# A change to a kernel

A Trainium2 kernel in Tile. Each change is traced through the code before it is run; then its result is given, and at the end why.

## The inputs

The reference program's inputs, by name, type and shape:

~~~text
L0_attn_x: float32 [8, 512, 256]
L0_attn_qkv_w: float32 [768, 256]
L0_attn_qkv_b: float32 [768]
L0_attn_w1w: float32 [64, 256]
L0_attn_w2w: float32 [64, 256]
L0_attn_r1w: float32 [64, 256]
L0_attn_r2w: float32 [64, 256]
L0_attn_memv_w: float32 [256, 256]
L0_attn_memv_b: float32 [256]
L0_attn_memg_w: float32 [16, 256]
L0_attn_memg_b: float32 [16]
L0_attn_mem_scale: float32 [16]
L0_attn_iter_mix: float32 []
L0_attn_out_w: float32 [256, 256]
L0_attn_out_b: float32 [256]
L0_attn_decay_logits: float32 [16]
L0_ffn_w1: float32 [4, 256, 1024]
L0_ffn_b1: float32 [4, 1024]
L0_ffn_w2: float32 [4, 1024, 256]
L0_ffn_b2: float32 [4, 256]
L0_ffn_wr: float32 [256, 4]
L0_ffn_br: float32 [4]
~~~

## The kernel

This version passes the check below. Parts that the changes do not touch are left out, as marked.

~~~python
from contextlib import ExitStack
import concourse.bass as bass
import concourse.tile as tile
from concourse import mybir
from concourse._compat import with_exitstack
from concourse.bass_types import dram_disjoint_views
from concourse.masks import make_identity
F32 = mybir.dt.float32
F32R = mybir.dt.float32r
BF16 = mybir.dt.bfloat16
I32 = mybir.dt.int32
AF = mybir.ActivationFunctionType
ALU = mybir.AluOpType
AX = mybir.AxisListType
PSUM = bass.MemoryType.PSUM
DRAM = bass.MemoryType.DRAM
P = 128
B, T, D, H, DH = 8, 512, 256, 16, 16
NC = T // P
KD = D // P
E, HID = 4, 1024
KH = HID // P
NL = 6
LN_EPS = 1e-5
BIG = 1e30
HUGE = 3e38
LEAST = -87.0
SCALE = DH**-0.5
NST = 4
ROW = 3 * DH
MAXROW = P - 2
VW = 32
GT = 256
ZONE = B * T + GT
G = 2 * B * T // GT + E - 1
IDLE = E * ZONE
RW = 264
R_GATE, R_ID = D, D + E
R_G, R_S, R_R, R_A, R_N = 0, 16, 32, 36, 37
L_W1, L_R1, L_W2, L_R2, L_G, L_U, L_N = 0, 96, 192, 288, 384, 400, 496
def f32(ap):
    return ap.bitcast(F32)
# ... lines 43 to 64 left out
    dbg=None,
):
    nc = tc.nc
    ET = mybir.EngineType
    keep = ctx.enter_context(tc.tile_pool(name="keep", bufs=1))
    ident = keep.tile([P, P], F32, name="ident")
    make_identity(nc, ident)
    neghalf = keep.tile([P, NC], F32, name="neghalf")
    nc.gpsimd.memset(neghalf, -0.5)
    dram = ctx.enter_context(tc.tile_pool(name="dram", bufs=1, space=DRAM))
    lists = nc.dram_tensor("lists", (IDLE + GT, RW), F32, kind="Internal").ap()
    ways = dram_disjoint_views(lists, 2 * B * NC + E + 1)
    acc = nc.dram_tensor("acc", (B * T + GT, D), F32, kind="Internal").ap()
    bgd = dram.tile([E, P, 2, KH], F32, name="bgd")
    ends = keep.tile([P, E], F32, name="ends")
    for e in range(E):
        nc.vector.memset(ends[:, e : e + 1], float(e * ZONE))
    with ExitStack() as sa:
        cons = sa.enter_context(tc.tile_pool(name="cons", bufs=1))
        sp_ = ExitStack()
        early = sp_.enter_context(tc.tile_pool(name="early", bufs=1, side="right"))
        px = sa.enter_context(tc.tile_pool(name="px", bufs=4))
        dr = sa.enter_context(tc.tile_pool(name="dr", bufs=2, space=DRAM))
        ps_mm = sa.enter_context(tc.tile_pool(name="ps_mm", bufs=3, space=PSUM))
        ps_s = sa.enter_context(tc.tile_pool(name="ps_s", bufs=2, space=PSUM))
        ps_t = sa.enter_context(tc.tile_pool(name="ps_t", bufs=2, space=PSUM))
        ps_o = sa.enter_context(tc.tile_pool(name="ps_o", bufs=1, space=PSUM))
        def mm(name):
            return ps_mm.tile([P, 512], F32, tag="mm", name=name)
        xs = {}
        su = ExitStack()
        p1 = p2 = su.enter_context(tc.tile_pool(name="su", bufs=2, side="right"))
        def load_x(b):
            xs[b] = px.tile([P, NC, RW], F32, tag="x", name=f"x{b}")
            nc.sync.dma_start(
                out=xs[b][:, :, :D], in_=x[b * T : (b + 1) * T, :].rearrange("(c p) d -> p c d", p=P)
            )
        def by_rows(src):
            return src.rearrange("(k p) m -> p k m", p=P)
        def split_weight(src, n, name, eng, st=None, pool=early):
            if st is None:
                st = p2.tile([P, KD, 512], F32, tag="wst", name=f"{name}_st")
                nc.sync.dma_start(out=st[:, :, :n], in_=by_rows(src))
            hi = pool.tile([P, KD, n], F32R, name=f"{name}_hi")
            lo = pool.tile([P, KD, n], F32R, name=f"{name}_lo")
            nc.scalar.copy(hi, st[:, :, :n])
            eng.tensor_tensor(lo, st[:, :, :n], f32(hi), ALU.subtract)
            return hi, lo
        load_x(0)
        wqk_s = split_weight(wqk, 2 * D, "wqk", nc.vector)
        qkb_sb = early.tile([P, 4], F32, name="qkb_sb")
        nc.sync.dma_start(out=qkb_sb, in_=qkb)
        dl = cons.tile([H, 1], F32, name="dl")
        nc.sync.dma_start(out=dl, in_=decay)
        rowb = cons.tile([P, R_N], F32, name="rowb")
        nc.sync.dma_start(out=rowb, in_=rows.to_broadcast([P, R_N]))
        wof = p1.tile([P, KD, D], F32, tag="wof", name="wof")
        nc.sync.dma_start(out=wof, in_=by_rows(wo))
        wme = p1.tile([P, KD, D], F32, tag="wme", name="wme")
        nc.sync.dma_start(out=wme, in_=by_rows(wm))
        st = p2.tile([P, KD, 512], F32, tag="wst", name="wvm_st")
# ... lines 126 to 137 left out
        wr_sb = cons.tile([P, KD, E], F32, name="wr_sb")
        nc.sync.dma_start(out=wr_sb, in_=wr.rearrange("(k p) m -> p k m", p=P))
        b1g = keep.tile([P, E, 2, KH], F32, name="b1g")
        nc.sync.dma_start(out=b1g[:, :, 0, :], in_=b1.rearrange("p (e k) -> p e k", e=E))
        gel = keep.tile([P, E, KH], F32, name="gel")
# ... lines 143 to 145 left out
        vb_sb = cons.tile([P, KD], F32, name="vb_sb")
        nc.sync.dma_start(out=vb_sb, in_=vb)
        causal = cons.tile([P, T], BF16, name="causal")
# ... lines 149 to 158 left out
        ones = cons.tile([P, P], F32, name="ones")
        nc.gpsimd.memset(ones, 1.0)
        before = cons.tile([P, P], F32, name="before")
# ... lines 162 to 170 left out
        before_b = cons.tile([P, P], BF16, name="before_b")
        nc.gpsimd.tensor_copy(before_b, before)
        ones_b = cons.tile([P, P], BF16, name="ones_b")
        nc.gpsimd.memset(ones_b, 1.0)
        lower = cons.tile([P, E, E], F32, name="lower")
# ... lines 176 to 178 left out
        qst = [cons.tile([P, 2, 2, T], F32R, name=f"qst{i}") for i in range(NST)]
        kst = [cons.tile([P, 2, T], F32R, name=f"kst{i}") for i in range(NST)]
# ... lines 181 to 183 left out
        vps = [cons.tile([P, NC, H, VW], F32, name=f"vp{i}") for i in range(2)]
# ... lines 185 to 187 left out
        mbr = early.tile([2, D], F32R, name="mbr")
        mbs = p1.tile([1, 2, D], F32R, name="mbs")
        mbf = p1.tile([1, D], F32, name="mbf")
        mb_sb = p1.tile([P, KD], F32, tag="mb_sb", name="mb_sb")
# ... lines 192 to 203 left out
        one2 = early.tile([2, P], F32R, name="one2")
        nc.vector.tensor_copy(one2, ones[0:2, :])
        cvec = cons.tile([P, D], F32, name="cvec")
        obb = p1.tile([P, D], F32, tag="obb", name="obb")
        nc.sync.dma_start(out=obb, in_=ob.to_broadcast([P, D]))
        vbb = p1.tile([P, KD, P], F32, tag="vbb", name="vbb")
# ... lines 210 to 215 left out
        al = cons.tile([P, 2], F32, name="al")
# ... lines 217 to 221 left out
        dec = early.tile([P, 2, NC, H], F32, name="dec")
        base = cons.tile([H, 2], F32, name="base")
# ... lines 224 to 230 left out
        for i in range(2):
            pw = p1.tile([H, T], F32, tag=f"pw{i}", name=f"pw{i}")
# ... lines 233 to 250 left out
        nc.vector.tensor_copy(dec.rearrange("p i c h -> p (i c h)"), dps[:, : 2 * NC * H])
        def three(ps, lhs, rhs, more=False):
            n = 3 * KD
            i = 0
            for k in range(KD):
                for a, w in ((0, 0), (0, 1), (1, 0)):
                    nc.tensor.matmul(
                        ps, lhsT=lhs(a, k), rhs=rhs(w, k),
                        start=(i == 0), stop=(i == n - 1 and not more),
                    )
                    i += 1
        su.close()
        p1 = sa.enter_context(tc.tile_pool(name="p1", bufs=1))
        p2 = sa.enter_context(tc.tile_pool(name="p2", bufs=2))
        e1 = sp_.enter_context(tc.tile_pool(name="e1", bufs=1, side="right"))
        e2 = sp_.enter_context(tc.tile_pool(name="e2", bufs=2, side="right"))
        pm = sp_.enter_context(tc.tile_pool(name="pm", bufs=4, side="right"))
        po = sa.enter_context(tc.tile_pool(name="po", bufs=5))
        mems, scrs, xsps, vals = {}, {}, {}, {}
        def stack(b, g):
            at = (4 * b + g) % NST
            for r in range(2):
                rows_ = slice(64 * r, 64 * r + ROW)
                heads = slice(g % 2 * 4 + r, g % 2 * 4 + r + 3, 2)
                for dst, m in ((qst[at][rows_, :, r, :], g // 2), (kst[at][rows_], 2 + g // 2)):
                    nc.sync.dma_start(
                        out=f32(dst), in_=scrs[b, m][heads].rearrange("p k t -> k p t")
                    )
        def project(b):
            xb = xs[b][:, :, :D]
            xsp = xsps[b] = e1.tile([P, 2, KD, T], F32R, tag="xsp", name=f"xsp{b}")
# ... lines 282 to 289 left out
                def post(cc=cc, tp=tp):
                    cols = slice(cc * 2 * P, (cc + 1) * 2 * P)
                    tpv = tp.rearrange("p (k t) -> p k t", k=KD)
                    nc.scalar.copy(xsp[:, 0, :, cols], tpv)
                    nc.vector.tensor_tensor(
                        xsp[:, 1, :, cols], tpv, f32(xsp[:, 0, :, cols]), ALU.subtract
                    )
                yield post
            for half in range(2):
                for m in (half, 2 + half):
# ... lines 300 to 305 left out
                    def post(m=m, ps=ps):
                        sp = e2.tile([P, 2, T], F32R, tag="qksp", name=f"qksp{b}_{m}")
                        nc.scalar.activation(
                            sp[:, 0, :], ps, AF.Identity, bias=qkb_sb[:, m : m + 1]
                        )
                        nc.vector.scalar_tensor_tensor(
                            sp[:, 1, :], ps, qkb_sb[:, m : m + 1], f32(sp[:, 0, :]),
                            ALU.add, ALU.subtract,
                        )
                        scr = dr.tile([8, ROW, T], F32, tag=f"scr{m}", name=f"scr{b}_{m}")
                        for i, a in enumerate((0, 0, 1) if m < 2 else (0, 1, 0)):
                            nc.sync.dma_start(
                                out=scr[:, i * DH : (i + 1) * DH, :], in_=f32(sp[:, a, :])
                            )
                        scrs[b, m] = scr
                        c = (m % 2) * 2 + m // 2
                        nc.gpsimd.tensor_tensor(xb[:, c, :], xb[:, c, :], cvec, ALU.add)
                    yield post
        def lines(b):
            xsp = xsps[b]
            pl = e1.tile([P, NC, L_N], F32, tag="pl", name=f"pl{b}")
            for c in range(NC):
# ... lines 328 to 333 left out
                def post(c=c, ps=ps):
                    nc.scalar.copy(pl[:, c, L_R1:], ps[:, : L_N - L_R1])
                    if c < NC - 1:
                        return
                    nc.gpsimd.memset(pl[0:1, 0, L_W1:L_R1], 0.0)
                    nc.sync.dma_start(
                        out=pl[1:P, :, L_W1:L_R1], in_=pl[0 : P - 1, :, L_U:]
                    )
                    nc.sync.dma_start(
                        out=pl[0:1, 1:NC, L_W1:L_R1], in_=pl[P - 1 : P, 0 : NC - 1, L_U:]
                    )
                    arg = vals[b, "arg"] = e2.tile([P, 2, NC, H], F32, tag="arg", name=f"arg{b}")
                    nc.vector.tensor_tensor(
                        arg[:, 1], pl[:, :, L_G:L_U],
                        rowb[:, R_G : R_G + H].unsqueeze(1).to_broadcast([P, NC, H]), ALU.add,
                    )
                vals[b, "pl"] = pl
                yield post
        def remember(b):
# ... lines 353 to 355 left out
            G = 2 * H
            t1 = e1.tile([P, NC, G, NL], F32, tag="t1", name=f"t1_{b}")
            t2 = e1.tile([P, NC, G, NL], F32, tag="t2", name=f"t2_{b}")
# ... lines 359 to 374 left out
            lw = e1.tile([P, NC, H, NL], F32, tag="lw", name=f"lw{b}")
            lr = e1.tile([P, NC, H, NL], F32, tag="lr", name=f"lr{b}")
# ... lines 377 to 385 left out
            rn = e1.tile([P, 2, NC * H], F32, tag="rn", name=f"rn{b}")
            NO = H * NL * NL
            for i, ln in enumerate((lw, lr)):
                sq = e2.tile([P, NO], F32, tag="ou", name=f"sq{b}_{i}")
# ... lines 390 to 399 left out
            sw = e1.tile([P, NC, H], F32, tag="sw", name=f"sw{b}")
# ... lines 401 to 404 left out
            lws_lrd = e1.tile(both, F32, tag="t1", name=f"lws_lrd{b}")
            lws, lrd = lws_lrd[:, 0], lws_lrd[:, 1]
            rdm_mix = e1.tile(both, F32, tag="t2", name=f"rdm_mix{b}")
# ... lines 408 to 410 left out
            def outer(c):
                ous[c] = ou = e2.tile([P, NO], F32, tag="ou", name=f"ou{b}_{c}")
                mat = [P, H, NL, NL]
                pool.tensor_tensor(
                    ou.rearrange("p (h i j) -> p h i j", h=H, i=NL),
                    lws[:, c].unsqueeze(3).to_broadcast(mat),
                    lw[:, c].unsqueeze(2).to_broadcast(mat),
                    ALU.mult,
                )
# ... lines 420 to 424 left out
            for c in range(NC):
                ou = ous.pop(c)
                for hf in range(2):
# ... lines 428 to 441 left out
                    if (c, hf) == (1, 0):
                        new = e1.tile([P, NO], F32, tag="run", name=f"run{b}")
# ... lines 444 to 448 left out
                    def post(c=c, hf=hf, ps=ps):
                        pv = ps[:, : NO // 2].rearrange("p (h i j) -> p h i j", h=H // 2, i=NL)
                        hs = slice(hf * (H // 2), (hf + 1) * (H // 2))
                        nc.vector.tensor_tensor(
                            pv, pv,
                            lrd[:, c, hs, :].unsqueeze(2).to_broadcast([P, H // 2, NL, NL]),
                            ALU.mult,
                        )
                        nc.vector.tensor_reduce(rdm[:, c, hs, :], pv, AX.X, ALU.add)
# ... lines 458 to 479 left out
            sg = e1.tile(each, F32, tag="sg", name=f"sg{b}")
            nc.vector.tensor_tensor(sg, arg[:, 0], arg[:, 1], ALU.mult)
            nc.vector.reciprocal(sg, sg)
            gated = e2.tile([P, NC], F32, tag="gated", name=f"gated{b}")
# ... lines 484 to 494 left out
        def values(b):
            xsp = xsps.pop(b)
            vp = vps[b % 2]
            for c in range(NC):
# ... lines 499 to 506 left out
                def post(c=c, ps=ps):
                    nc.scalar.copy(
                        vp[:, c, :, 0:DH], ps[:, :D].rearrange("p (h d) -> p h d", d=DH)
                    )
                    mems[b, c] = pm.tile([P, D], F32, tag="mem", name=f"mem{b}_{c}")
                    nc.scalar.copy(mems[b, c], ps[:, D:])
                yield post
        lows = {}
        def scores(b, h):
            at, p, r = (4 * b + h // 4) % NST, h % 4 // 2, h % 2
            if h % 4 == 0:
                lows[b, h // 4] = p2.tile([P, 4, NC], F32, tag="low", name=f"low{b}_{h // 4}")
            low = lows[b, h // 4]
            for blocks in (((0, 2 * P), (1, 2 * P)), ((2, 3 * P),), ((3, T),)):
                ps = ps_s.tile([P, T], F32, tag="s", name=f"s{b}_{h}_{blocks[0][0]}")
                for i, (c, w) in enumerate(blocks):
                    nc.tensor.matmul(
                        ps[:, i * w : (i + 1) * w],
                        lhsT=qst[at][:MAXROW, p, r, c * P : (c + 1) * P],
                        rhs=kst[at][:MAXROW, p, :w],
                        start=True, stop=True,
                    )
                for i, (c, w) in enumerate(blocks):
                    n = (c + 1) * P
                    junk = p2.tile([P, T], BF16, tag="junk", name=f"junk{b}_{h}_{c}")
                    nc.vector.tensor_tensor_reduce(
                        out=junk[:, :n], in0=ps[:, i * w : i * w + n], in1=causal[:, T - n :],
                        scale=-1.0, scalar=HUGE, op0=ALU.add, op1=ALU.min,
                        accum_out=low[:, h % 4, c : c + 1],
                    )
                yield
        def greatest(b, g):
            at = (4 * b + g) % NST
            low = lows.pop((b, g))
            ls = p2.tile([P, 4, 2, NC], F32R, tag="ls", name=f"ls{b}_{g}")
# ... lines 542 to 548 left out
            def post():
                lt = p2.tile([32, P], F32R, tag="lt", name=f"lt{b}_{g}")
                nc.scalar.copy(lt, tp[:32, :P])
                for j in range(4):
                    nc.sync.dma_start(
                        out=f32(qst[at][MAXROW:, j // 2, j % 2, :]),
                        in_=f32(lt[8 * j : 8 * j + 8, :]),
                    )
            yield post
        outs = {}
        SHARE = (((0, 0),), ((3, 3 * P), (1, 0)), ((2, 0),))
        BANKS = [(i, heads) for i in range(2) for heads in ((0,), (1,), (2,), (3,))]
        BANKS += [(2, (0, 2)), (2, (1, 3))]
        def weigh(b, g):
            at = (4 * b + g) % NST
            pts = {}
            def bank(i, heads):
                w = T if i < 2 else 2 * P
                if heads[0] == 0:
                    pts[i] = p2.tile([P, 4, w], F32, tag=f"pt{w}", name=f"pt{b}_{g}_{i}")
                st = ps_t.tile([P, T], F32, tag="t", name=f"st{b}_{g}_{i}_{heads[0]}")
                for k, j in enumerate(heads):
                    for kc, at0 in SHARE[i]:
                        p, r = j // 2, j % 2
                        n = max(T - kc * P, 2 * P)
                        end = k * w + at0 + T - kc * P
                        nc.tensor.matmul(
                            st[:, end - n : end],
                            lhsT=kst[at][:, p, kc * P : (kc + 1) * P],
                            rhs=qst[at][:, p, r, T - n :],
                            start=True, stop=True,
                        )
                nc.scalar.activation(
                    pts[i][:, heads[0] :: 2, :w][:, : len(heads)],
                    st.rearrange("p (j q) -> p j q", q=w),
                    AF.Exp, scale=SCALE,
                )
                if (i, heads) in ((0, (3,)), (1, (3,)), (2, (1, 3))):
                    for _, at0 in SHARE[i]:
                        diag = pts[i][:, :, at0 : at0 + P]
                        nc.gpsimd.affine_select(
                            out=diag, in_=diag, compare_op=ALU.is_ge, fill=0.0,
                            base=0, pattern=[[0, 4], [1, P]], channel_multiplier=-1,
                        )
            def sums(i):
                if i == 0:
                    outs[b, g, "ps"] = ps_o.tile([P, T], F32, tag="o", name=f"o{b}_{g}")
                o = outs[b, g, "ps"]
                for kc, at0 in SHARE[i]:
                    for j in range(4):
                        nc.tensor.matmul(
                            o[32 * j : 32 * j + VW, kc * P :],
                            lhsT=vps[b % 2][:, kc, 4 * g + j, :],
                            rhs=pts[i][:, j, at0 : at0 + T - kc * P],
                            start=(i == 0), stop=(i == 2),
                            tile_position=(0, 32 * j),
                        )
                if i == 2:
                    outs[b, g] = po.tile([P, T], F32, tag="oT", name=f"oT{b}_{g}")
                    nc.scalar.copy(outs[b, g], outs.pop((b, g, "ps")))
            return bank, sums
        def post(b):
            row = xs[b]
            y = row[:, :, :D]
            st = p2.tile([P, NC, 6], F32, tag="ln_st", name=f"ln_st{b}")
            mv = p2.tile([P, NC, 2], F32, tag="ln_mv", name=f"ln_mv{b}")
            so, ss = {}, {}
            def turn(c):
                tp = mm(f"otp{b}_{c}")
                for g in range(4):
                    nc.tensor.transpose(
                        tp[:, g * P : (g + 1) * P], outs[b, g][:, c * P : (c + 1) * P], ident
                    )
                def after():
                    tv = tp.rearrange("p (h w) -> p h w", w=VW)
                    rr = p2.tile([P, H, 1], F32, tag="rr", name=f"rr{b}_{c}")
                    nc.vector.reciprocal(rr, tv[:, :, DH : DH + 1])
                    so[c] = p2.tile([P, D], F32, tag="so", name=f"so{b}_{c}")
                    nc.vector.tensor_tensor(
                        so[c].rearrange("p (h d) -> p h d", h=H), tv[:, :, :DH],
                        rr.to_broadcast([P, H, DH]), ALU.mult,
                    )
                return after
            def back(c):
# ... lines 633 to 637 left out
                def after():
                    ss[c] = p2.tile([P, 2, D], F32R, tag="ss", name=f"ss{b}_{c}")
                    nc.scalar.copy(ss[c][:, 0, :], tp[:, :D])
                    nc.vector.tensor_tensor(
                        ss[c][:, 1, :], tp[:, :D], f32(ss[c][:, 0, :]), ALU.subtract
                    )
                return after
            def out_(c):
# ... lines 646 to 651 left out
                def after():
                    nc.vector.tensor_tensor(y[:, c, :], ps[:, :D], y[:, c, :], ALU.add)
                    nc.vector.bn_stats(st[:, c, :], y[:, c, :])
                    nc.vector.bn_aggr(mv[:, c, :], st[:, c, :])
                    return norm if c % 2 else None
                def norm():
                    two = slice(c - 1, c + 1)
                    ve = p2.tile([P, 2], F32, tag="ln_ve", name=f"ln_ve{b}_{c}")
                    nc.vector.tensor_scalar(ve, mv[:, two, 1], LN_EPS, None, ALU.add)
                    rstd = p2.tile([P, 2], F32, tag="ln_rstd", name=f"ln_rstd{b}_{c}")
                    nc.gpsimd.tensor_tensor(rstd, ve, neghalf[:, :2], ALU.pow)
                    def apply():
                        for i in range(2):
                            at = y[:, c - 1 + i, :]
                            nc.vector.tensor_scalar(
                                at, at, mv[:, c - 1 + i, 0:1], rstd[:, i : i + 1],
                                ALU.subtract, ALU.mult,
                            )
                    return apply
                return after
            yield turn(0)
            yield turn(1)
# ... lines 674 to 680 left out
        def route(b):
# ... lines 682 to 684 left out
            def logits(cc):
                for i in range(2):
                    c = 2 * cc + i
                    for k in range(KD):
                        nc.tensor.matmul(
                            lps[:, c * E : (c + 1) * E],
                            lhsT=x1T[cc][:, k, i * P : (i + 1) * P],
                            rhs=wr_sb[:, k, :],
                            start=(k == 0), stop=(k == KD - 1),
                        )
            for cc in range(NC // 2):
# ... lines 696 to 705 left out
                def after(cc=cc, tp=tp):
                    x1T[cc] = p1.tile([P, KD, 2 * P], F32, tag="x1T", name=f"x1T{b}_{cc}")
                    nc.scalar.copy(x1T[cc], tp.rearrange("p (k t) -> p k t", k=KD))
                yield after
            nc.sync.dma_start(
                out=acc[b * T : (b + 1) * T, :].rearrange("(c p) d -> p c d", p=P), in_=y
            )
            logits(1)
            few = [P, NC, E]
            rank = p2.tile(few, F32, tag="rank", name=f"rank{b}")
            sel = p2.tile([P, NC + 1, E], BF16, tag="sel", name=f"sel{b}")
            cum = p2.tile([P, NC + 1, E], BF16, tag="cum", name=f"cum{b}")
            def choose():
                lg = p2.tile(few, F32, tag="lg", name=f"lg{b}")
                nc.vector.tensor_tensor(
                    lg, lps[:, : NC * E].rearrange("p (c e) -> p c e", e=E),
                    rowb[:, R_R : R_R + E].unsqueeze(1).to_broadcast(few), ALU.add,
                )
                pair = [P, NC, E, E]
                mine, other = lg.unsqueeze(3).to_broadcast(pair), lg.unsqueeze(2).to_broadcast(pair)
                gt = p2.tile(pair, F32, tag="gt", name=f"gt{b}")
                eq = p2.tile(pair, F32, tag="eq", name=f"eq{b}")
                nc.vector.tensor_tensor(gt, other, mine, ALU.is_gt)
                nc.vector.tensor_tensor(eq, other, mine, ALU.is_equal)
                nc.vector.tensor_tensor(
                    eq, eq, lower.unsqueeze(1).to_broadcast(pair), ALU.mult
                )
                nc.vector.tensor_tensor(gt, gt, eq, ALU.add)
                nc.vector.tensor_reduce(rank, gt, AX.X, ALU.add)
                nc.vector.tensor_scalar(sel[:, :NC, :], rank, 1.5, None, ALU.is_lt)
                nc.vector.memset(sel[:, NC, :], 0.0)
                nc.vector.memset(cum[:, 0, :], 0.0)
                for c in range(NC):
                    nc.vector.tensor_tensor(cum[:, c + 1, :], cum[:, c, :], sel[:, c, :], ALU.add)
                top = p2.tile([P, NC], F32, tag="top", name=f"top{b}")
                nc.vector.tensor_reduce(top, lg, AX.X, ALU.max)
                nc.vector.tensor_tensor(lg, lg, top.unsqueeze(2).to_broadcast(few), ALU.subtract)
                nc.scalar.activation(lg, lg, AF.Exp)
                nc.gpsimd.memset(row[:, :, R_ID + 1 :], 0.0)
                nc.gpsimd.iota(
                    row[:, :, R_ID : R_ID + 1].bitcast(I32), pattern=[[P, NC], [0, 1]],
                    base=b * T, channel_multiplier=1,
                )
                def gates():
                    nc.vector.tensor_tensor(lg, lg, sel[:, :NC, :], ALU.mult)
                    nc.vector.tensor_reduce(top, lg, AX.X, ALU.add)
                    nc.vector.reciprocal(top, top)
                    got = row[:, :, R_GATE : R_GATE + E]
                    nc.vector.tensor_tensor(got, lg, top.unsqueeze(2).to_broadcast(few), ALU.mult)
                    if dbg is not None:
                        nc.sync.dma_start(out=dbg[b], in_=got)
                return gates
            yield choose
            pps = mm(f"place{b}")
            n = (NC + 1) * E
            nc.tensor.matmul(
                pps[:, :n], lhsT=before_b, rhs=sel.rearrange("p c e -> p (c e)"),
                start=True, stop=False,
            )
            nc.tensor.matmul(
                pps[:, :n], lhsT=ones_b, rhs=cum.rearrange("p c e -> p (c e)"),
                start=False, stop=True,
            )
            at = p2.tile([P, 2, NC], I32, tag="at", name=f"at{b}")
            def places():
                place = p2.tile(few, F32, tag="place", name=f"place{b}")
                nc.vector.tensor_tensor(
                    place, pps[:, : NC * E].rearrange("p (c e) -> p c e", e=E),
                    ends.unsqueeze(1).to_broadcast(few), ALU.add,
                )
                nc.vector.tensor_tensor(ends, pps[:, NC * E : n], ends, ALU.add)
                atf = p2.tile([P, 2, NC], F32, tag="atf", name=f"atf{b}")
                for k in range(2):
                    mine = p2.tile(few, F32, tag="mine", name=f"mine{b}_{k}")
                    nc.vector.scalar_tensor_tensor(
                        mine, rank, float(k), place, ALU.is_equal, ALU.mult
                    )
                    nc.vector.tensor_reduce(atf[:, k, :], mine, AX.X, ALU.add)
                nc.vector.tensor_copy(at, atf)
# ... lines 785 to 795 left out
        def expert_weights(pool, raws):
            w2r.append(pool.tile([P, E, 2, KH, D], F32R, name="w2r"))
            csum.append(pool.tile([P, D], F32, name="csum"))
            w, cs = w2r[0], csum[0]
            bb = pool.tile([E, D], F32, name="b2b")
            parts = pool.tile([P, 2, D], F32, name="cparts")
# ... lines 802 to 804 left out
            def load(i):
                e, q = pieces[i]
                got[i] = raws.tile([P, n, D], F32, tag="raw", name=f"w2raw{e}_{q}")
                nc.sync.dma_start(
                    out=got[i],
                    in_=w2[e].rearrange("(m p) d -> p m d", p=P)[:, q * n : (q + 1) * n, :],
                )
# ... lines 812 to 840 left out
            def post():
                nc.vector.tensor_copy(cs, ps[:, :D])
            yield post
        LAG = 6
        END = 16 * B + LAG + 4
        PLAN = """
            gX G,m r
            X m r,r
            X,m r r
            X,m r r
            gX,m G r,m
            X r,m L
            L,m L,m L
            L,m O OW
            gV GO OW
            VM OW OW
            V,M OW O
            V,M OW OW
            gO,M G OW,M
            MW R MW
# ... lines 861 to 863 left out
        PLAN = [
# ... lines 865 to 868 left out
        def settle():
            now = list(pending)
            pending.clear()
            for f in now:
                more = f()
                if more is not None:
                    pending.append(more)
# ... lines 876 to 878 left out
        }
        def step(kind, b):
            if not 0 <= b < B:
                return
            if (kind, b) not in work:
                work[kind, b] = made[kind](b)
            f = next(work[kind, b], None)
            if f is not None:
                pending.append(f)
        def aux(names, b, h):
            settle()
            for k in names:
                if k in "XLVM":
                    step(k, b + 1)
                elif k == "m":
                    step("M", b)
                elif k in "OR":
                    step(k, b - 1)
                elif k == "r":
                    step("R", b - 2)
                elif k == "W":
                    if "W" in work:
                        f = next(work["W"], None)
                        if f is not None:
                            pending.append(f)
                elif k in "gG":
                    q = 4 * b + h // 4 - 1
                    if 0 <= q < 4 * B:
                        if k == "g":
                            work["G", q] = greatest(q // 4, q % 4)
                        f = next(work["G", q])
                        if f is not None:
                            pending.append(f)
        with tc.manual_schedule(engines={ET.PE, ET.Activation, ET.DVE, ET.Pool}):
# ... lines 913 to 919 left out
            for s in range(END):
# ... lines 921 to 926 left out
                if s == 16 * (B - 1) + 7:
                    sp_.close()
                    last = ctx.enter_context(
                        tc.tile_pool(name="last", bufs=1, side="right", reuse_waits="tile")
                    )
                    raws = sa.enter_context(
                        tc.tile_pool(name="raws", bufs=2, side="right", reuse_waits="tile")
# ... lines 934 to 949 left out
                for j in range(3):
# ... lines 951 to 953 left out
                    if j == 2 and i != 0 or j == 0 and i == 0:
                        for f, a in sums:
                            f(a)
                    aux(PLAN[h][j], b, h)
            settle()
            for k in "W" * 20:
                aux(k, B, 0)
            for k in "OOOOOOOOOOOO......RRRR...RRRRRRRR":
                aux(k.replace(".", ""), B, 0)
            settle()
    w2r, csum = w2r[0], csum[0]
    with ExitStack() as sb:
        f1 = sb.enter_context(tc.tile_pool(name="f1", bufs=1, reuse_waits="tile"))
        f2 = sb.enter_context(tc.tile_pool(name="f2", bufs=2, reuse_waits="tile"))
        f3 = sb.enter_context(tc.tile_pool(name="f3", bufs=3, reuse_waits="tile"))
        f6 = sb.enter_context(tc.tile_pool(name="f6", bufs=6, reuse_waits="tile"))
        f8 = sb.enter_context(tc.tile_pool(name="f8", bufs=8, reuse_waits="tile"))
        ps_x = sb.enter_context(tc.tile_pool(name="ps_x", bufs=1, space=PSUM, reuse_waits="tile"))
        ps_h = sb.enter_context(tc.tile_pool(name="ps_h", bufs=4, space=PSUM, reuse_waits="tile"))
        ps_y = sb.enter_context(tc.tile_pool(name="ps_y", bufs=3, space=PSUM, reuse_waits="tile"))
        def small(shape, name, dt=F32):
            return f1.tile(shape, dt, name=name)
# ... lines 976 to 986 left out
        TG = GT // P
# ... lines 988 to 1041 left out
        def fetch_rows(g):
            xg = f6.tile([P, TG * RW], F32, tag="xg", name=f"xg{g}")
            xg = xg.rearrange("p (c d) -> p c d", c=TG)
            bg = f6.tile([P, 2, KH], F32, tag="bg", name=f"bg{g}")
            at = nc.values_load(reg[0:1, 0, g : g + 1], engines=[ET.SP], min_val=0, max_val=IDLE)
            nc.sync.dma_start(out=xg, in_=lists[bass.ds(at, GT), :].rearrange(view, p=P))
            group[g] = dict(xg=xg, bg=bg)
        def fetch_weights(g):
            w1g = f2.tile([P, 2, KD, HID], F32R, tag="w1g", name=f"w1g{g}")
            raw = f2.tile([P, KD, HID], F32, tag="raw", name=f"raw{g}")
            e = nc.values_load(reg[0:1, 1, g : g + 1], engines=[ET.SP], min_val=0, max_val=E - 1)
            nc.sync.dma_start(
                out=raw, in_=w1[bass.ds(e, 1)].rearrange("e (k p) h -> p (e k) h", p=P)
            )
            nc.sync.dma_start(
                out=group[g]["bg"], in_=bgd[bass.ds(e, 1)].rearrange("e p s k -> p (e s) k")
            )
            group[g].update(w1g=w1g, raw=raw)
        def ids(g, c):
            return bass.IndirectOffsetOnAxis(
                ap=group[g]["xg"][:, c, R_ID : R_ID + 1].bitcast(I32), axis=0
            )
        def split(g, k):
            w1g, raw = group[g]["w1g"], group[g]["raw"][:, k, :]
            nc.scalar.copy(w1g[:, 0, k, :], raw)
            nc.vector.tensor_tensor(w1g[:, 1, k, :], raw, f32(w1g[:, 0, k, :]), ALU.subtract)
        def gather(g):
            xg = group[g]["xg"]
            prev = f2.tile([P, TG, D], F32, tag="prev", name=f"prev{g}")
# ... lines 1071 to 1074 left out
            mine = f2.tile([P, TG, E], F32, tag="mine", name=f"mine{g}")
# ... lines 1076 to 1079 left out
            gate = f2.tile([P, TG], F32, tag="gate", name=f"gate{g}")
            nc.vector.tensor_reduce(gate, mine, AX.X, ALU.add)
            group[g].update(prev=prev, gate=gate)
        def turn(g):
            xg = group[g]["xg"]
            tp = ps_x.tile([P, KD, GT], F32, tag="x", name=f"xt{g}")
            for k in range(KD):
                for i in range(TG):
                    nc.tensor.transpose(
                        tp[:, k, i * P : (i + 1) * P], xg[:, i, k * P : (k + 1) * P], ident
                    )
            xsp = f2.tile([P, 2, KD, GT], F32R, tag="xsp", name=f"xgs{g}")
            nc.scalar.copy(xsp[:, 0], tp)
            nc.vector.tensor_tensor(xsp[:, 1], tp, f32(xsp[:, 0]), ALU.subtract)
            group[g]["xsp"] = xsp
        def hidden(g, m):
            gr = group[g]
            if m == 0:
                gr["hs"] = f2.tile([P, 2, KH, GT], F32R, tag="hs", name=f"hs{g}")
            ps = ps_h.tile([P, GT], F32, tag="h", name=f"h{g}_{m}")
# ... lines 1100 to 1107 left out
            gr["hf", m] = hf = f8.tile([P, GT], F32, tag="hf", name=f"hf{g}_{m}")
            nc.scalar.activation(hf, ps, AF.Gelu, bias=gr["bg"][:, 0, m : m + 1])
        def lead(g, m):
            gr = group[g]
            nc.scalar.activation(
                gr["hs"][:, 0, m, :], gr["hf", m], AF.Identity, bias=gr["bg"][:, 1, m : m + 1]
            )
        def tail(g, m):
            gr = group[g]
            hs, bg, hf = gr["hs"], gr["bg"], gr["hf", m]
            nc.vector.scalar_tensor_tensor(
                hs[:, 1, m, :], hf, bg[:, 1, m : m + 1], f32(hs[:, 0, m, :]),
                ALU.add, ALU.subtract,
            )
        def outputs(g, c):
            gr = group[g]
            if c == 0:
                gr["z"] = f2.tile([P, TG, D], F32, tag="z", name=f"z{g}")
# ... lines 1126 to 1128 left out
            gr["ps", c] = ps = ps_y.tile([P, D], F32, tag="y", name=f"y{g}_{c}")
# ... lines 1130 to 1138 left out
        def add(g, c):
            gr = group[g]
            nc.vector.scalar_tensor_tensor(
                gr["z"][:, c, :], gr["ps", c], gr["gate"][:, c : c + 1], gr["prev"][:, c, :],
                ALU.mult, ALU.add,
            )
            nc.gpsimd.indirect_dma_start(
                out=accs[c], out_offset=ids(g, c), in_=gr["z"][:, c, :], in_offset=None
            )
        def finish(g):
            gr = group[g]
            y = f2.tile([P, TG, D], F32, tag="fin", name=f"fin{g}")
# ... lines 1151 to 1154 left out
            st = f2.tile([P, TG, 6], F32, tag="st", name=f"st{g}")
            mv = f2.tile([P, TG, 2], F32, tag="mv", name=f"mv{g}")
# ... lines 1157 to 1160 left out
            ve = f2.tile([P, TG], F32, tag="ve", name=f"ve{g}")
            nc.vector.tensor_scalar(ve, mv[:, :, 1], LN_EPS, None, ALU.add)
            rstd = f2.tile([P, TG], F32, tag="rstd", name=f"rstd{g}")
# ... lines 1164 to 1172 left out
            for c in range(TG):
# ... lines 1174 to 1176 left out
                for p in first:
                    tc.add_manual_dep(
# ... lines 1179 to 1185 left out
        EARLY = 6
# ... lines 1187 to 1241 left out
    def lines(w):
        return w.reshape(H, 4, D)[:, comps, :].reshape(H * 6, D)
# ... lines 1244 to 1274 left out
def kernel(**inputs):
# ... lines 1276 to 1279 left out
    for name, v in arrays_of(inputs).items():
        feeds[f"in_{name}"] = v
        dt = mybir.dt.from_np(v.dtype)
        args.append(nc.dram_tensor(f"in_{name}", v.shape, dt, kind="ExternalInput").ap())
    args.append(nc.dram_tensor("out_y", (B * T + GT, D), F32, kind="ExternalOutput").ap())
# ... lines 1285 to 1289 left out
~~~

## The check

Each version is built for the chip and then run in the instruction-level simulator with its race detector on. The run must end, and the outputs must be finite and agree with the reference within bounds. A version can fail by a data race, a semaphore race, a deadlock, NaN or inf, wrong values, a read of memory that it has not written, or a refusal by the build. The simulator fills memory that was never written with NaN and refuses most reads of bytes that still belong to an earlier tile. Tile gives a tile its slot at its first write; tiles of one tag take their slots in the order in which the code first writes them, while other ready work may be reordered; a deadlock over slots is found when the kernel is built.

## Change 1, to the kernel above

~~~diff
--- before.py
+++ after.py
@@ -517,20 +517,21 @@
             if h % 4 == 0:
                 lows[b, h // 4] = p2.tile([P, 4, NC], F32, tag="low", name=f"low{b}_{h // 4}")
             low = lows[b, h // 4]
-            for blocks in (((0, 2 * P), (1, 2 * P)), ((2, 3 * P),), ((3, T),)):
+            for blocks in (((0, 0), (1, P)), ((2, 0),), ((3, 0),)):
                 ps = ps_s.tile([P, T], F32, tag="s", name=f"s{b}_{h}_{blocks[0][0]}")
-                for i, (c, w) in enumerate(blocks):
+                for c, at0 in blocks:
+                    n = (c + 1) * P
                     nc.tensor.matmul(
-                        ps[:, i * w : (i + 1) * w],
+                        ps[:, at0 : at0 + n],
                         lhsT=qst[at][:MAXROW, p, r, c * P : (c + 1) * P],
-                        rhs=kst[at][:MAXROW, p, :w],
+                        rhs=kst[at][:MAXROW, p, :n],
                         start=True, stop=True,
                     )
-                for i, (c, w) in enumerate(blocks):
+                for c, at0 in blocks:
                     n = (c + 1) * P
                     junk = p2.tile([P, T], BF16, tag="junk", name=f"junk{b}_{h}_{c}")
                     nc.vector.tensor_tensor_reduce(
-                        out=junk[:, :n], in0=ps[:, i * w : i * w + n], in1=causal[:, T - n :],
+                        out=junk[:, :n], in0=ps[:, at0 : at0 + n], in1=causal[:, T - n :],
                         scale=-1.0, scalar=HUGE, op0=ALU.add, op1=ALU.min,
                         accum_out=low[:, h % 4, c : c + 1],
                     )
@@ -556,7 +557,7 @@
                     )
             yield post
         outs = {}
-        SHARE = (((0, 0),), ((3, 3 * P), (1, 0)), ((2, 0),))
+        SHARE = (((0, 0),), ((1, 0), (3, 3 * P)), ((2, 0),))
         BANKS = [(i, heads) for i in range(2) for heads in ((0,), (1,), (2,), (3,))]
         BANKS += [(2, (0, 2)), (2, (1, 3))]
         def weigh(b, g):
@@ -570,12 +571,11 @@
                 for k, j in enumerate(heads):
                     for kc, at0 in SHARE[i]:
                         p, r = j // 2, j % 2
-                        n = max(T - kc * P, 2 * P)
-                        end = k * w + at0 + T - kc * P
+                        first = k * w + at0
                         nc.tensor.matmul(
-                            st[:, end - n : end],
+                            st[:, first : first + T - kc * P],
                             lhsT=kst[at][:, p, kc * P : (kc + 1) * P],
-                            rhs=qst[at][:, p, r, T - n :],
+                            rhs=qst[at][:, p, r, kc * P :],
                             start=True, stop=True,
                         )
                 nc.scalar.activation(
@@ -610,8 +610,7 @@
         def post(b):
             row = xs[b]
             y = row[:, :, :D]
-            st = p2.tile([P, NC, 6], F32, tag="ln_st", name=f"ln_st{b}")
-            mv = p2.tile([P, NC, 2], F32, tag="ln_mv", name=f"ln_mv{b}")
+            mv = p2.tile([P, 3, NC], F32, tag="ln_mv", name=f"ln_mv{b}")
             so, ss = {}, {}
             def turn(c):
                 tp = mm(f"otp{b}_{c}")
@@ -649,25 +648,35 @@
                     lambda a, k: ss[c][:, a, k * P : (k + 1) * P],
                     lambda w, k: wo_s[w][:, k, :],
                 )
+                two = slice(c - 1, c + 1)
                 def after():
-                    nc.vector.tensor_tensor(y[:, c, :], ps[:, :D], y[:, c, :], ALU.add)
-                    nc.vector.bn_stats(st[:, c, :], y[:, c, :])
-                    nc.vector.bn_aggr(mv[:, c, :], st[:, c, :])
-                    return norm if c % 2 else None
-                def norm():
-                    two = slice(c - 1, c + 1)
-                    ve = p2.tile([P, 2], F32, tag="ln_ve", name=f"ln_ve{b}_{c}")
-                    nc.vector.tensor_scalar(ve, mv[:, two, 1], LN_EPS, None, ALU.add)
-                    rstd = p2.tile([P, 2], F32, tag="ln_rstd", name=f"ln_rstd{b}_{c}")
-                    nc.gpsimd.tensor_tensor(rstd, ve, neghalf[:, :2], ALU.pow)
-                    def apply():
-                        for i in range(2):
-                            at = y[:, c - 1 + i, :]
-                            nc.vector.tensor_scalar(
-                                at, at, mv[:, c - 1 + i, 0:1], rstd[:, i : i + 1],
-                                ALU.subtract, ALU.mult,
-                            )
-                    return apply
+                    nc.vector.tensor_tensor_reduce(
+                        out=y[:, c, :], in0=ps[:, :D], in1=y[:, c, :], scale=1.0, scalar=0.0,
+                        op0=ALU.add, op1=ALU.add, accum_out=mv[:, 0, c : c + 1],
+                    )
+                    return mean if c % 2 else None
+                def mean():
+                    nc.vector.tensor_scalar(mv[:, 0, two], mv[:, 0, two], -1.0 / D, None, ALU.mult)
+                    for i in (c - 1, c):
+                        sq = p2.tile([P, D], BF16, tag="sq", name=f"sqy{b}_{i}")
+                        nc.scalar.activation(
+                            sq, y[:, i, :], AF.Square, bias=mv[:, 0, i : i + 1],
+                            accum_out=mv[:, 1, i : i + 1],
+                        )
+                    return scale
+                def scale():
+                    nc.vector.tensor_scalar(
+                        mv[:, 1, two], mv[:, 1, two], 1.0 / D, LN_EPS, ALU.mult, ALU.add
+                    )
+                    nc.gpsimd.tensor_tensor(mv[:, 1, two], mv[:, 1, two], neghalf[:, :2], ALU.pow)
+                    return shift
+                def shift():
+                    nc.vector.tensor_tensor(mv[:, 2, two], mv[:, 0, two], mv[:, 1, two], ALU.mult)
+                    for i in (c - 1, c):
+                        nc.scalar.activation(
+                            y[:, i, :], y[:, i, :], AF.Identity,
+                            bias=mv[:, 2, i : i + 1], scale=mv[:, 1, i : i + 1],
+                        )
                 return after
             yield turn(0)
             yield turn(1)
@@ -714,47 +723,51 @@
             few = [P, NC, E]
             rank = p2.tile(few, F32, tag="rank", name=f"rank{b}")
             sel = p2.tile([P, NC + 1, E], BF16, tag="sel", name=f"sel{b}")
-            cum = p2.tile([P, NC + 1, E], BF16, tag="cum", name=f"cum{b}")
+            lg = p2.tile(few, F32, tag="lg", name=f"lg{b}")
+            pair = [P, NC, E, E]
+            gt = p2.tile(pair, F32, tag="gt", name=f"gt{b}")
+            eq = p2.tile(pair, F32, tag="eq", name=f"eq{b}")
+            top = p2.tile([P, NC], F32, tag="top", name=f"top{b}")
+            mine, other = lg.unsqueeze(3).to_broadcast(pair), lg.unsqueeze(2).to_broadcast(pair)
             def choose():
-                lg = p2.tile(few, F32, tag="lg", name=f"lg{b}")
                 nc.vector.tensor_tensor(
                     lg, lps[:, : NC * E].rearrange("p (c e) -> p c e", e=E),
                     rowb[:, R_R : R_R + E].unsqueeze(1).to_broadcast(few), ALU.add,
                 )
-                pair = [P, NC, E, E]
-                mine, other = lg.unsqueeze(3).to_broadcast(pair), lg.unsqueeze(2).to_broadcast(pair)
-                gt = p2.tile(pair, F32, tag="gt", name=f"gt{b}")
-                eq = p2.tile(pair, F32, tag="eq", name=f"eq{b}")
-                nc.vector.tensor_tensor(gt, other, mine, ALU.is_gt)
-                nc.vector.tensor_tensor(eq, other, mine, ALU.is_equal)
-                nc.vector.tensor_tensor(
-                    eq, eq, lower.unsqueeze(1).to_broadcast(pair), ALU.mult
-                )
-                nc.vector.tensor_tensor(gt, gt, eq, ALU.add)
-                nc.vector.tensor_reduce(rank, gt, AX.X, ALU.add)
-                nc.vector.tensor_scalar(sel[:, :NC, :], rank, 1.5, None, ALU.is_lt)
                 nc.vector.memset(sel[:, NC, :], 0.0)
-                nc.vector.memset(cum[:, 0, :], 0.0)
-                for c in range(NC):
-                    nc.vector.tensor_tensor(cum[:, c + 1, :], cum[:, c, :], sel[:, c, :], ALU.add)
-                top = p2.tile([P, NC], F32, tag="top", name=f"top{b}")
-                nc.vector.tensor_reduce(top, lg, AX.X, ALU.max)
-                nc.vector.tensor_tensor(lg, lg, top.unsqueeze(2).to_broadcast(few), ALU.subtract)
-                nc.scalar.activation(lg, lg, AF.Exp)
                 nc.gpsimd.memset(row[:, :, R_ID + 1 :], 0.0)
                 nc.gpsimd.iota(
                     row[:, :, R_ID : R_ID + 1].bitcast(I32), pattern=[[P, NC], [0, 1]],
                     base=b * T, channel_multiplier=1,
                 )
-                def gates():
-                    nc.vector.tensor_tensor(lg, lg, sel[:, :NC, :], ALU.mult)
-                    nc.vector.tensor_reduce(top, lg, AX.X, ALU.add)
-                    nc.vector.reciprocal(top, top)
-                    got = row[:, :, R_GATE : R_GATE + E]
-                    nc.vector.tensor_tensor(got, lg, top.unsqueeze(2).to_broadcast(few), ALU.mult)
-                    if dbg is not None:
-                        nc.sync.dma_start(out=dbg[b], in_=got)
+                return choose2
+            def choose2():
+                nc.vector.tensor_tensor(gt, other, mine, ALU.is_gt)
+                nc.vector.tensor_tensor(eq, other, mine, ALU.is_equal)
+                nc.vector.tensor_reduce(top, lg, AX.X, ALU.max)
+                return choose3
+            def choose3():
+                nc.vector.tensor_tensor(
+                    eq, eq, lower.unsqueeze(1).to_broadcast(pair), ALU.mult
+                )
+                nc.vector.tensor_tensor(lg, lg, top.unsqueeze(2).to_broadcast(few), ALU.subtract)
+                nc.vector.tensor_tensor(gt, gt, eq, ALU.add)
+                nc.scalar.activation(lg, lg, AF.Exp)
+                return choose4
+            def choose4():
+                nc.vector.tensor_reduce(rank, gt, AX.X, ALU.add)
+                nc.vector.tensor_scalar(sel[:, :NC, :], rank, 1.5, None, ALU.is_lt)
                 return gates
+            def gates():
+                nc.vector.tensor_tensor(lg, lg, sel[:, :NC, :], ALU.mult)
+                nc.vector.tensor_reduce(top, lg, AX.X, ALU.add)
+                return gates2
+            def gates2():
+                nc.vector.reciprocal(top, top)
+                got = row[:, :, R_GATE : R_GATE + E]
+                nc.vector.tensor_tensor(got, lg, top.unsqueeze(2).to_broadcast(few), ALU.mult)
+                if dbg is not None:
+                    nc.sync.dma_start(out=dbg[b], in_=got)
             yield choose
             pps = mm(f"place{b}")
             n = (NC + 1) * E
@@ -762,10 +775,12 @@
                 pps[:, :n], lhsT=before_b, rhs=sel.rearrange("p c e -> p (c e)"),
                 start=True, stop=False,
             )
-            nc.tensor.matmul(
-                pps[:, :n], lhsT=ones_b, rhs=cum.rearrange("p c e -> p (c e)"),
-                start=False, stop=True,
-            )
+            for c in range(NC):
+                nc.tensor.matmul(
+                    pps[:, (c + 1) * E : n].rearrange("p (c e) -> p c e", e=E),
+                    lhsT=ones_b, rhs=sel[:, c : c + 1, :].to_broadcast([P, NC - c, E]),
+                    start=False, stop=(c == NC - 1),
+                )
             at = p2.tile([P, 2, NC], I32, tag="at", name=f"at{b}")
             def places():
                 place = p2.tile(few, F32, tag="place", name=f"place{b}")
@@ -844,19 +859,19 @@
         LAG = 6
         END = 16 * B + LAG + 4
         PLAN = """
-            gX G,m r
-            X m r,r
+            gX m G
+            X m m
+            X,m R r
             X,m r r
-            X,m r r
-            gX,m G r,m
+            gX,m r G,m
             X r,m L
-            L,m L,m L
-            L,m O OW
-            gV GO OW
+            L,m r,L,m L
+            L,m r,O OW
+            gV r,O GOW
             VM OW OW
             V,M OW O
             V,M OW OW
-            gO,M G OW,M
+            gO,M OW G,M
             MW R MW
             MW R MW
             M R,W M
@@ -893,7 +908,7 @@
                 elif k == "m":
                     step("M", b)
                 elif k in "OR":
-                    step(k, b - 1)
+                    step(k, b - (2 if k == "R" and h < 8 else 1))
                 elif k == "r":
                     step("R", b - 2)
                 elif k == "W":
@@ -959,7 +974,7 @@
             for k in "W" * 20:
                 aux(k, B, 0)
             for k in "OOOOOOOOOOOO......RRRR...RRRRRRRR":
-                aux(k.replace(".", ""), B, 0)
+                aux(k.replace(".", ""), B, 15)
             settle()
     w2r, csum = w2r[0], csum[0]
     with ExitStack() as sb:
~~~

### Trace

1. Hunks in order.
 - `scores`: PSUM `ps` column ranges; `kst` reads narrowed to `n`.
 - `SHARE`: order of `(1, 0)` and `(3, 3 * P)`. `bank`: `st` columns, `qst` columns.
 - `post`: `ln_st`, `ln_ve` and `ln_rstd` go, `mv` becomes [P, 3, NC], tag `sq` is new. The chain is now `after`, `mean`, `scale`, `shift`.
 - `route`: `cum` goes. `choose` splits into `choose`, `choose2`, `choose3`, `choose4`, `gates`, `gates2`. `pps` takes four broadcast matmuls.
 - `PLAN`: places of m, G, r, R, O, W.
 - `aux`: `R` with h < 8 means b - 2. The tail loop passes h = 15.

2. `scores` ranges. Blocks (0,0) and (1,P) write 0:128 and 128:384 of one bank; c=2 writes 0:384; c=3 writes 0:512. The reductions read exactly `ps[:, at0 : at0 + n]`. Does the second `start=True` in a shared bank harm the first? It clears bits, not data, as the Trainium skill's PSUM page says, and each product is one matmul. Nothing accumulates there, so the data of c=0 stays.

3. `bank`. For i=1, w=512: kc=1 writes 0:384 from `qst` 128:, kc=3 writes 384:512 from `qst` 384:. For i=2, w=256: k=0 writes 0:256 and k=1 writes 256:512, both from `qst` 256:. The Exp reads all 512 columns, all written. In `sums`, i=1 now adds kc=1 before kc=3, both with start False, after i=0 covered all columns of each quadrant. A sum in another order is harmless.

4. LN arithmetic. `accum_out=mv[:, 0, c]` holds the row sum, and `mean` makes it -mean. Square with that bias and accumulator gives the squared deviations. `scale` forms var + eps and raises it to -0.5 on Pool, in SBUF. `shift` computes rstd*y - mean*rstd. `mv[:, 2, two]` is written before its use as bias. `sq` adds 2 x 512 bytes per partition while small tiles go, so growth is small. At c=0, `two` is slice(-1, 1), but `mean` runs only for odd c.

5. LN chain against readers. One `settle` per `aux` advances each chain by one link. O calls in the new plan: (7,1), (7,2), (8,1), (8,2), (9,1), (9,2), (10,1), (10,2), (11,1), (11,2), (12,0), (12,1): twelve. If the twelfth yields `out_(3)` (the body is partly left out), `after` runs at (12,2), `mean` at (13,0), `scale` at (13,1), `shift` at (13,2). The second R, at (14,1), transposes chunks 2 and 3 after that. Chunks 0 and 1 end by (13,0) if `out_(1)` is at the tenth O or earlier, and the first R is at (13,1). Consistent.

6. G and m. G moves from column 1 to column 2 of rows 0, 4, 8 and 12, one per group still, so `next(work["G", q])` has its second yield. Its post settles at column 0 of the following row. `LAG = 6` suggests weighing starts at 4q+6 or later, but those lines are left out. The m calls rise from 10 to 11; `next(..., None)` tolerates an extra one.

7. R counts. Old: 3 at rows 13-15, then 9 `r`. New: 3 at rows 13-15, then (2,1), (2,2), (3,1), (3,2), (4,1), (5,1), (6,1), (7,1), (8,1): 9. Total 12 both ways. Visible yields of `route`: two `after`, then `choose`; the one after the `pps` matmuls is left out. The 2*NC = 8 scatters suggested by `ways` would make 12, and the tail string has 4 + 8 R.

8. `pps` columns. The first matmul covers 0:20 with start. Then c=0 adds sel[0] to blocks 1..4, c=1 adds sel[1] to 2..4, c=2 to 3..4 and c=3 to 4. Block 4 holds totals, since `sel[:, NC, :]` is zero. This equals the old prefix sum. Columns outside the last matmul carry no stop, and the PSUM page says setting `last_mm` has no observable effect on hardware.

9. When is `sel[:, :NC, :]` written relative to those matmuls? It is now written only in `choose4`, by `nc.vector.tensor_scalar(sel[:, :NC, :], rank, 1.5, ...)`. Four settles are needed after the step that yields `choose`. In the main plan the third R is (15,1). `choose` runs at (15,2), `choose2` at (0,0), `choose3` at (0,1), `choose4` at (0,2), `gates` at (1,0), `gates2` at (1,1). The fourth R is (2,1). That gap is long enough, for b = 0 to 6.

10. The last batch, b=7, takes R only from the tail: `"OOOOOOOOOOOO......RRRR...RRRRRRRR"`. In the loop END = 16*8 + 10 = 138, so b=8 reaches h=9 and rows 13-15 never come for it. Its R steps there serve b - 2 = 6. With h=15 the tail addresses b - 1 = 7, correctly.
 - First R: transposes, chunk pair 0.
 - Second R: settle, transposes, chunk pair 1.
 - Third R: settle, `logits(1)`, yields `choose`.
 - Fourth R: settle runs `choose`, which writes `lg` and `sel[:, NC, :]` and returns `choose2`. Then `step` resumes `route` at once and issues the `pps` matmuls with `rhs=sel.rearrange("p c e -> p (c e)")`.
 At that point `sel[:, :NC, :]` of batch 7 has no write. In the old code the single `choose` wrote it in that same settle. The three dots come after the fourth R, too late.

11. Could hidden lines of `route` shift this? One extra hidden yield before `choose` would make it the fourth R, and the dots would then supply the settles. But the main plan would then have `choose` yielded at (2,1) and the `pps` step at (2,2), one settle apart, and the same read fails for b=0. Two extra yields put them at consecutive R in the tail again. No such count suits both sequences.

12. Order of the consequence. PE, DVE, Activation and Pool follow the manual order, and dependencies follow traced order, so the matmul cannot wait for the later `choose4` write. The slot of `sel7` was taken by the memset of its last block; the other 16 columns still belong to the earlier `sel` tile in that slot. Next settle: `choose2`, then `places` (its yield is left out), which would read `rank` before `choose4` gives `rank7` any write. Both are reads without a writer, not races or merely wrong numbers.

13. Weighing. The LN rewrite, the PSUM ranges and the block sums hold. The certain fault is the tail `RRRR`, which leaves one settle between `choose` and the matmuls that read `sel`. The forecast is a refused read of bytes the new tile has not written, with batch 7's `sel` met before `rank`.

Verdict before the run: it reads memory that it has not written, or goes out of bounds (chance of passing: 5 in 100).

### Result

The version read memory that it had not written, or went out of bounds.

~~~text
RuntimeError: Attempt to read data for sbuf tensor sel7_8467 (id: 1292) accessed memory that's potentially conflicting with
  - sel5_7170 (line 725, id: 1091)
~~~

## Trying a fix

Step 10 found it: the refused read of `sel7` is the fourth tail R's `pps` matmul, and the conflicting bytes are `sel5`'s, two batches back in a two-slot tag. Three settles must come between the third and fourth R; with three there, at least one of the later dots must stay for `gates` and `gates2`.

~~~diff
--- before.py
+++ after.py
@@ -974,5 +974,5 @@
             for k in "W" * 20:
                 aux(k, B, 0)
-            for k in "OOOOOOOOOOOO......RRRR...RRRRRRRR":
+            for k in "OOOOOOOOOOOO......RRR...R...RRRRRRRR":
                 aux(k.replace(".", ""), B, 15)
             settle()
~~~

The three new dots run `choose`, `choose2` and `choose3`; the fourth R settles `choose4` before its matmuls, so `sel7` and `rank7` are written. The old dots still run `gates`, `places` and `gates2` before the fifth R. The R count stays 12 and no tile is added. A left-out yield, or a late race or numeric fault hidden by this one, remains possible; the earlier batches passing the same reads makes success likely. Chance of passing: 85 in 100.

The patched version passed the check.

The run confirms that the new order passes; the patched version was not run on a chip. The patch cures the fault and keeps the split chain; it only adds settles in the drain. "the later dots must stay" leans on left-out scatter lines. The message names tiles, not the instruction; in the printed code the `pps` matmuls of the fourth tail R are the only reads of `sel7` traced before `choose4` writes it. By the printed lines all six dots could instead follow the third R, with `places` then run by the fifth R's settle.

## Why change 1 failed

The rule comes from the code and the message: each `settle()` runs one link of a chain, and dependencies follow traced order, so a read traced before a write does not wait for that write.

In the kernel before the change, one `choose` wrote all of `sel` within a single settle, so the unspaced `RRRR` was enough.

A chip would be harmed too (not run): by the code, the matmuls would count batch 5's selections and give batch 7 wrong places in `lists`.

The trace in hindsight. Step 10 decided it, by walking the tail for batch 7 to the fourth R. Step 12 foresaw that the memset claims the slot while 16 columns belong to the earlier tile. Recounted: 12 O, 11 m against 10, 9 R or r after three R, and END 138. Step 12's second fault, `places` reading `rank7` before `choose4`, is absent from the patched version, where the fourth R's own settle writes `rank` before `places` is yielded. Steps 5, 6 and 7 leaned on left-out lines of `out_`, the weighing lag and the scatters; step 11 reasoned about hidden yields. The passing run leaves no failure in these or in the LN rewrite within the simulator.

To carry over. When one deferred step is split into a chain that advances one link per settle, count the settles between its start and the first reader in every driver of the schedule, the drain string for the last batch included.
